# A change to a kernel

A Trainium2 kernel in Tile for eight cores. Each change is traced through the code before it is run; then its result is given, and at the end why.

## The inputs

From the reference program:

~~~python
kernel_name = 'mk_sandwich_d2_jaxref_r8_ad774d'
~~~

The reference program's inputs, by name, type and shape, before any split over the cores:

~~~text
L0_attn_hidden_states: bfloat16 [8, 256, 256]
L0_attn_w_qkv: bfloat16 [256, 768]
L0_attn_b_qkv: bfloat16 [768]
L0_attn_w_proj: bfloat16 [256, 256]
L0_attn_b_proj: bfloat16 [256]
L0_ffn_router_w: bfloat16 [256, 64]
L0_ffn_router_bias: bfloat16 [64]
L0_ffn_wg: bfloat16 [64, 256, 64]
L0_ffn_wu: bfloat16 [64, 256, 64]
L0_ffn_wd: bfloat16 [64, 64, 256]
L0_ffn_swg: bfloat16 [2, 256, 256]
L0_ffn_swu: bfloat16 [2, 256, 256]
L0_ffn_swd: bfloat16 [2, 256, 256]
L1_attn_W_in: bfloat16 [9248, 256]
L1_attn_conv_w: bfloat16 [512, 1, 4]
L1_attn_conv_b: bfloat16 [512]
L1_attn_A_log: bfloat16 [32]
L1_attn_D_param: bfloat16 [512]
L1_attn_dt_bias: bfloat16 [32]
L1_attn_W_out: bfloat16 [256, 512]
L1_ffn_W0: bfloat16 [1024, 256]
L1_ffn_bias0: bfloat16 [1024]
L1_ffn_W1: bfloat16 [256, 1024]
L1_ffn_bias1: bfloat16 [256]
~~~

## The kernel

This version passes the check below.

~~~python
import math
import numpy as np
import ml_dtypes
from concourse import mybir
import concourse.bass as bass
BF = mybir.dt.bfloat16
F32 = mybir.dt.float32
ACTF = mybir.ActivationFunctionType
ALU = mybir.AluOpType
AX = mybir.AxisListType
def input_shard_spec():
    return {"L0_attn_hidden_states": (("core_a", "core_b", "hbm"), None, None)}
def _consts():
    bf = ml_dtypes.bfloat16
    ident = np.eye(128, dtype=np.float32)
    q = np.arange(128)
    mask = np.where(q[None, :] <= q[:, None], 0.0, -1.0e30).astype(np.float32)
    rows = np.zeros((2, 1280), np.float32)
    rows[0, 0:256] = 1.0
    rows[1, 0:256] = np.arange(256)
    slopes = np.float32([2.0 ** (-0.5 * (i + 1)) for i in range(16)])
    for h in range(16):
        r = slopes[h]
        for s in range(3):
            v = np.float32(np.asarray(r, bf))
            rows[0, 256 + 32 * h + 17 + s] = v
            r = np.float32(r - v)
            rows[1, 768 + 32 * h + 17 + s] = 1.0
        rows[0, 768 + 32 * h + 16] = 1.0
    eh = np.zeros((128, 32), np.float32)
    for s in range(3):
        for h in range(32):
            eh[(0, 64, 96)[s] + h, h] = 1.0
    big = np.concatenate([ident, mask, eh], axis=1).astype(bf)
    rows = rows.astype(bf)
    tri = (q[:, None] <= q[None, :]).astype(np.float32)
    tri2 = (q[:, None] > q[None, :]).astype(np.float32)
    return big, rows, np.concatenate([tri, tri2], axis=1).astype(np.float32)
def kernel(tc, ins, outs):
    nc = tc.nc
    out = outs[0]
    PE, V, A, G = nc.tensor, nc.vector, nc.scalar, nc.gpsimd
    cb_np, row_np, tri_np = _consts()
    row_d = nc.inline_tensor(row_np, name="kconst_row")
    cb_d = nc.inline_tensor(cb_np, name="kconst_bf")
    tri_d = nc.inline_tensor(tri_np, name="kconst_f32")
    def bcast(ap1d, n):
        return bass.AP(tensor=ap1d.tensor, offset=ap1d.offset, ap=[[0, 128], [1, n]])
    from contextlib import ExitStack
    with ExitStack() as es:
        wp = es.enter_context(tc.tile_pool(name="wp", bufs=1))
        sp = es.enter_context(tc.tile_pool(name="sp", bufs=2))
        sm = es.enter_context(tc.tile_pool(name="sm", bufs=2))
        rot = es.enter_context(tc.tile_pool(name="rot", bufs=4))
        pw = es.enter_context(tc.tile_pool(name="pw", bufs=4, space=bass.MemoryType.PSUM))
        pp = es.enter_context(tc.tile_pool(name="pp", bufs=1, space=bass.MemoryType.PSUM))
        pa = es.enter_context(tc.tile_pool(name="pa", bufs=2, space=bass.MemoryType.PSUM))
        def wk(dt=F32):
            return pw.tile([128, 512 if dt == F32 else 1024], dt, name="wk", tag="wk")
        def pk(t, dt=F32):
            return pp.tile([128, 512 if dt == F32 else 1024], dt, name=f"pk{t}", tag=f"pk{t}")
        def acc():
            return pa.tile([128, 512], F32, name="acc", tag="acc")
        def warm(ps, n):
            for _ in range(n):
                PE.matmul(ps[:], ident, zer[:, 0:1].broadcast_to([128, 512]), start=True, stop=True, skip_group_check=True)
        x_in = ins["L0_attn_hidden_states"]
        cst = wp.tile([128, 288], BF, name="cst")
        rowc = wp.tile([128, 1280], BF, name="rowc")
        bA = wp.tile([128, 1024], BF, name="bA")
        wqkv = wp.tile([128, 2, 768], BF, name="wqkv")
        va = wp.tile([128, 2, 16, 17], BF, name="va")
        mhalf = wp.tile([128, 1], F32, name="mhalf")
        bB = wp.tile([128, 1824], BF, name="bB")
        zer = wp.tile([128, 272], BF, name="zer")
        wqp = wp.tile([128, 2, 16, 32], BF, name="wqp", tag="at_wqp")
        wkp = wp.tile([128, 2, 16, 32], BF, name="wkp", tag="at_wkp")
        npads = [wp.tile([128, 512], BF, name=f"npad{t}") for t in range(2)]
        xball = wp.tile([128, 2, 256], BF, name="xball")
        xb = [xball[:, t, :] for t in range(2)]
        nc.sync.dma_start(out=xball[:], in_=x_in[0].rearrange("(t p) n -> p t n", t=2))
        nc.sync.dma_start(out=wqkv[:], in_=ins["L0_attn_w_qkv"].rearrange("(k p) n -> p k n", k=2))
        G.memset(mhalf[:], -0.5)
        G.memset(rowc[:], 0.0)
        V.memset(wkp[:], 0.0)
        V.memset(bA[:], 0.0)
        V.memset(wqp[:], 0.0)
        A.dma_start(out=cst[:], in_=cb_d[:, :])
        nc.sync.dma_start(out=rowc[0:2, :], in_=row_d[:, :])
        nc.sync.dma_start(out=bA[0:1, 0:768], in_=ins["L0_attn_b_qkv"].rearrange("(o n) -> o n", o=1))
        nc.sync.dma_start(out=bA[0:1, 768:1024], in_=ins["L0_attn_b_proj"].rearrange("(o n) -> o n", o=1))
        A.preload_act_table_set("exp_and_others")
        V.memset(zer[:], 0.0)
        G.memset(bB[:], 0.0)
        ident, mask, eh = cst[:, 0:128], cst[:, 128:256], cst[:, 256:288]
        posrow, browq, browk = rowc[:, 0:256], rowc[:, 256:768], rowc[:, 768:1280]
        onesrow = rowc[:, 0:128]
        wproj = wp.tile([128, 2, 256], BF, name="wproj")
        nc.sync.dma_start(out=wproj[:], in_=ins["L0_attn_w_proj"].rearrange("(k p) n -> p k n", k=2))
        rw = wp.tile([128, 2, 64], BF, name="rw")
        nc.sync.dma_start(out=rw[:], in_=ins["L0_ffn_router_w"].rearrange("(p k) n -> p k n", k=2))
        rbias = wp.tile([128, 64], BF, name="rbias")
        nc.sync.dma_start(out=rbias[:], in_=bcast(ins["L0_ffn_router_bias"][:], 64))
        alog = wp.tile([128, 32], BF, name="alog")
        nc.sync.dma_start(out=alog[:], in_=bcast(ins["L1_attn_A_log"][:], 32))
        Win = ins["L1_attn_W_in"]
        cw = wp.tile([128, 512, 4], BF, name="cw")
        wvT = wp.tile([128, 2, 512], BF, name="wvT")
        nc.sync.dma_start(out=cw[:].rearrange("p a b -> p (a b)"), in_=bcast(ins["L1_attn_conv_w"][:, :, :].flatten(), 2048))
        nc.sync.dma_start_transpose(out=wvT[:], in_=Win[0:512, :])
        swg = wp.tile([128, 2, 2, 256], BF, name="swg")
        nc.sync.dma_start(out=swg[:], in_=ins["L0_ffn_swg"].rearrange("s (p k) f -> p s k f", k=2))
        swu = wp.tile([128, 2, 2, 256], BF, name="swu")
        nc.sync.dma_start(out=swu[:], in_=ins["L0_ffn_swu"].rearrange("s (p k) f -> p s k f", k=2))
        swd = wp.tile([128, 4, 256], BF, name="swd")
        nc.sync.dma_start(out=swd[:], in_=ins["L0_ffn_swd"].rearrange("s (m p) d -> p (s m) d", p=128))
        NCH = 8
        NTANH = 3
        wg, wu, wd = [], [], []
        for c in range(NCH):
            a = wp.tile([128, 8, 2, 64], BF, name=f"wg{c}")
            nc.sync.dma_start(out=a[:], in_=ins["L0_ffn_wg"][8 * c:8 * c + 8].rearrange("e (p k) f -> p e k f", k=2))
            b = wp.tile([128, 8, 2, 64], BF, name=f"wu{c}")
            nc.sync.dma_start(out=b[:], in_=ins["L0_ffn_wu"][8 * c:8 * c + 8].rearrange("e (p k) f -> p e k f", k=2))
            d = wp.tile([128, 4, 256], BF, name=f"wd{c}")
            nc.sync.dma_start(out=d[:], in_=ins["L0_ffn_wd"][8 * c:8 * c + 8].rearrange("(m e) f d -> (e f) m d", e=2))
            wg.append(a)
            wu.append(b)
            wd.append(d)
        tri = wp.tile([128, 256], F32, name="tri")
        nc.sync.dma_start(out=tri[:], in_=tri_d[:, :])
        Dbc = wp.tile([128, 512], BF, name="Dbc")
        nc.sync.dma_start(out=Dbc[:], in_=bcast(ins["L1_attn_D_param"][:], 512))
        for nm, o, n in (("L1_attn_conv_b", 0, 512), ("L1_attn_dt_bias", 512, 32), ("L1_ffn_bias0", 544, 1024), ("L1_ffn_bias1", 1568, 256)):
            nc.sync.dma_start(out=bB[0:1, o:o + n], in_=ins[nm].rearrange("(o n) -> o n", o=1))
        wgtT = wp.tile([128, 2, 512], BF, name="wgtT")
        nc.sync.dma_start_transpose(out=wgtT[:], in_=Win[512:1024, :])
        wdtT = wp.tile([128, 2, 32], BF, name="wdtT")
        nc.sync.dma_start_transpose(out=wdtT[:], in_=Win[9216:9248, :])
        wBT, wCT = [], []
        for c in range(4):
            a = wp.tile([128, 2, 1024], BF, name=f"wBT{c}", tag=f"wBTt{c}")
            nc.sync.dma_start_transpose(out=a[:], in_=Win[1024 + 1024 * c:2048 + 1024 * c, :])
            b = wp.tile([128, 2, 1024], BF, name=f"wCT{c}")
            nc.sync.dma_start_transpose(out=b[:], in_=Win[5120 + 1024 * c:6144 + 1024 * c, :])
            wBT.append(a)
            wCT.append(b)
        woT = wp.tile([128, 4, 256], BF, name="woT")
        nc.sync.dma_start_transpose(out=woT[:], in_=ins["L1_attn_W_out"][:, :])
        w0T = []
        w1T = []
        for k in range(2):
            a = wp.tile([128, 1, 1024], BF, name=f"w0T{k}")
            nc.sync.dma_start_transpose(out=a[:], in_=ins["L1_ffn_W0"][:, 128 * k:128 * k + 128])
            w0T.append(a[:, 0, :])
            a = wp.tile([128, 4, 256], BF, name=f"w1T{k}")
            nc.sync.dma_start_transpose(out=a[:], in_=ins["L1_ffn_W1"][:, 512 * k:512 * k + 512])
            w1T.append(a)
        qT = wp.tile([128, 4, 256], BF, name="qT", tag="at_qT")
        kT = wp.tile([128, 4, 256], BF, name="kT", tag="at_kT")
        def rstd(mv):
            rs = sm.tile([128, 1], F32, name="rs", tag="rs", bufs=4)
            ve = sm.tile([128, 1], F32, name="ve", tag="ve", bufs=4)
            V.tensor_scalar(ve[:], mv[:, 1:2], 1e-5, None, op0=ALU.add)
            G.tensor_tensor(rs[:], ve[:], mhalf[:], op=ALU.pow)
            return rs
        def stats(src):
            st = sm.tile([128, 6], F32, name="st", tag="st", bufs=4)
            V.bn_stats(out=st[:], in_=src)
            mv = sm.tile([128, 2], F32, name="mv", tag="mv", bufs=4)
            V.bn_aggr(out=mv[:], in_=st[:])
            return mv, rstd(mv)
        def norm(src, dst):
            mv, rs = stats(src)
            V.tensor_scalar(dst, src, mv[:, 0:1], rs[:], op0=ALU.subtract, op1=ALU.mult)
        def post(y, xold, name):
            mv, rs = stats(y)
            tmp = sp.tile([128, 256], F32, name="lnt", tag="lnt")
            V.tensor_scalar(tmp[:], y, mv[:, 0:1], None, op0=ALU.subtract)
            xn = sp.tile([128, 256], F32, name=name, tag="x2" if name == "x2" else "x13")
            V.scalar_tensor_tensor(xn[:], tmp[:], rs[:], xold, op0=ALU.mult, op1=ALU.add)
            return xn
        def transT(t, src_aps, dst, eng, ps=None):
            ps = pk(t, BF) if ps is None else ps
            n = len(src_aps)
            for i, s in enumerate(src_aps):
                PE.transpose(ps[:, 128 * i:128 * i + 128], s, ident)
            o = ps[:, 0:128 * n].rearrange("p (k n) -> p k n", k=n)
            if eng is A:
                A.copy(dst, o)
            else:
                V.tensor_copy(dst, o)
        def v4(ps):
            return ps[:].rearrange("p (a b) -> p a b", a=4)
        wj = wp.tile([128, 4, 2, 512], BF, name="wj")
        aexp = wp.tile([128, 32], F32, name="aexp")
        def attn(t):
            T = slice(128 * t, 128 * t + 128)
            def banks(diag, lhs, rhs):
                bks = [wk() for _ in range(4)]
                if diag:
                    for i in range(4):
                        PE.matmul(v4(bks[i]), lhs, rhs.rearrange("p (o n) -> p o n", o=1).broadcast_to([128, 4, 128]), start=True, stop=True)
                return bks
            if t == 0:
                b1 = banks(True, ident, mask)
            xn = sp.tile([128, 256], BF, name="xn1", tag="xn", bufs=3)
            mv, rs = stats(xb[t])
            yield
            V.tensor_scalar(xn[:], xb[t], mv[:, 0:1], rs[:], op0=ALU.subtract, op1=ALU.mult)
            xT = sp.tile([128, 2, 128], BF, name="x1T", tag="xT", bufs=4)
            transT(t, [xn[:, 0:128], xn[:, 128:256]], xT[:], V)
            yield
            def vproj():
                ps = pk(1 - t)
                for k in range(2):
                    PE.matmul(ps[:, 0:256], xT[:, k, :], wqkv[:, k, 512:768], start=(k == 0), stop=False)
                PE.matmul(ps[:, 0:256], onesrow, bA[:, 512:768], start=False, stop=True)
                A.copy(va[:, t, :, 0:16], ps[:, 0:256].rearrange("p (h d) -> p h d", h=16))
            for (w, br, dst) in ((wkp, browk, kT), (wqp, browq, qT)):
                ps = pk(0 if w is wkp else 1)
                for m in range(4):
                    o = ps[:, 128 * m:128 * m + 128]
                    for k in range(2):
                        PE.matmul(o, w[:, k, 4 * m:4 * m + 4, :], xT[:, k, :], start=(k == 0), stop=False)
                    PE.matmul(o, br[:, 128 * m:128 * m + 128], posrow[:, T], start=False, stop=True)
                A.copy(dst[:, :, T], v4(ps))
                if t == 1 and w is wqp:
                    vproj()
                yield
            mx = []
            blocks = [(kt, i) for kt in range(t + 1) for i in range(4)]
            bks = {}
            def score(n):
                kt, i = blocks[n]
                K = slice(128 * kt, 128 * kt + 128)
                if t == 0:
                    bk = b1[i]
                else:
                    bk = pk(i % 2)
                    if kt == t:
                        warm(bk, 1 if i in (0, 1) else 0)
                        PE.matmul(v4(bk), ident, mask.rearrange("p (o n) -> p o n", o=1).broadcast_to([128, 4, 128]), start=True, stop=True)
                for m in range(4):
                    R = slice(32 * i, 32 * i + 32)
                    PE.matmul(bk[:, 128 * m:128 * m + 128], qT[R, m, T], kT[R, m, K], start=(kt != t), stop=True, skip_group_check=True)
                bks[n] = bk
            def reduce(n):
                kt, i = blocks[n]
                if i == 0:
                    mx.append(sm.tile([128, 4, 4], F32, name="nm", tag="nm"))
                V.tensor_reduce(mx[kt][:, :, i], v4(bks.pop(n)), axis=AX.X, op=ALU.max, negate=True)
            if t == 0:
                for n in range(4):
                    score(n)
                    reduce(n)
                yield
                vproj()
                yield
            else:
                score(0)
                yield
                for n in range(8):
                    if n < 7:
                        score(n + 1)
                    reduce(n)
                    yield
            if t == 0:
                b2 = banks(True, mask, ident)
            npad = npads[t]
            dst = npad[:].rearrange("p (a b) -> p a b", a=16)[:, :, 16]
            if t == 0:
                V.tensor_copy(dst, mx[0][:].rearrange("p a b -> p (a b)"))
            else:
                V.tensor_tensor(dst, mx[0][:].rearrange("p a b -> p (a b)"), mx[1][:].rearrange("p a b -> p (a b)"), op=ALU.min)
            yield
            if t == 1:
                b2 = banks(True, mask, ident)
            ps = pa.tile([128, 1024], BF, name="npT", tag="acc") if t == 0 else pk(1, BF)
            for m in range(4):
                PE.transpose(ps[:, 128 * m:128 * m + 128], npad[:, 128 * m:128 * m + 128], ident)
            q2 = sp.tile([128, 4, 128], BF, name="q2", tag="w1k", bufs=4)
            V.tensor_tensor(q2[:], qT[:, :, T], ps[:, 0:512].rearrange("p (a b) -> p a b", a=4), op=ALU.add)
            yield
            av = acc()
            PE.matmul(av[:, 0:272], ident, zer[:], start=True, stop=True, skip_group_check=True)
            blocks2 = [(kt, i) for kt in range(t, -1, -1) for i in range(4)]
            n = len(blocks2)
            ps_ = {}
            for idx in range(n + 4):
                if idx < n:
                    kt, i = blocks2[idx]
                    K = slice(128 * kt, 128 * kt + 128)
                    bk = b2[i] if kt == t else wk()
                    for m in range(4):
                        R = slice(32 * i, 32 * i + 32)
                        PE.matmul(bk[:, 128 * m:128 * m + 128], kT[R, m, K], q2[R, m, :], start=(kt != t), stop=True, skip_group_check=True)
                    p = rot.tile([128, 4, 128], BF, name="P", tag="P", bufs=5)
                    A.activation(p[:], v4(bk), ACTF.Exp)
                    ps_[idx] = p
                if idx >= 4:
                    kt, i = blocks2[idx - 4]
                    p = ps_.pop(idx - 4)
                    for m in range(4):
                        h = 4 * m + i
                        PE.matmul(av[:, 17 * h:17 * h + 17], p[:, m, :], va[:, kt, h, :], start=False, stop=True, skip_group_check=True)
                if t == 1 and idx == 3:
                    warm(pk(1), 4)
                if t == 1 and idx == 5:
                    warm(pk(1), 2)
                if idx in ((0, 1, 2, 3, 5) if t == 0 else (3, 5, 7)):
                    yield
            yield
            av3 = av[:, 0:272].rearrange("p (h d) -> p h d", h=16)
            ri = sm.tile([128, 16], F32, name="ri", tag="ri")
            V.reciprocal(ri[:], av3[:, :, 16])
            at = sp.tile([128, 256], BF, name="at", tag="at")
            V.tensor_tensor(at[:].rearrange("p (h d) -> p h d", h=16), av3[:, :, 0:16], ri[:].rearrange("p (h o) -> p h o", o=1).broadcast_to([128, 16, 16]), op=ALU.mult)
            yield
            if t == 1:
                warm(pk(1), 2)
            aT = sp.tile([128, 2, 128], BF, name="aT", tag="xT", bufs=4)
            transT(t, [at[:, 0:128], at[:, 128:256]], aT[:], V, wk(BF) if t == 0 else pk(1, BF))
            yield
            y = pk(t)
            for k in range(2):
                PE.matmul(y[:, 0:256], aT[:, k, :], wproj[:, k, :], start=(k == 0), stop=False)
            PE.matmul(y[:, 0:256], onesrow, bA[:, 768:1024], start=False, stop=True)
            mv, rs = stats(y[:, 0:256])
            tmp = sp.tile([128, 256], F32, name="lnt", tag="lnt")
            V.tensor_scalar(tmp[:], y[:, 0:256], mv[:, 0:1], None, op0=ALU.subtract)
            yield
            xn = sp.tile([128, 256], F32, name="x1", tag="x13")
            V.scalar_tensor_tensor(xn[:], tmp[:], rs[:], xb[t], op0=ALU.mult, op1=ALU.add)
            X1[t] = xn
            yield
        def moe(t):
            x1 = X1[t]
            xn = sp.tile([128, 256], BF, name="xn2", tag="xn", bufs=3)
            mv, rs = stats(x1[:])
            if t == 1:
                yield
            V.tensor_scalar(xn[:], x1[:], mv[:, 0:1], rs[:], op0=ALU.subtract, op1=ALU.mult)
            xn_k = xn[:].rearrange("p (n k) -> p k n", k=2)
            xT = sp.tile([128, 2, 128], BF, name="x2T", tag="xT", bufs=4)
            transT(t, [xn_k[:, 0, :], xn_k[:, 1, :]], xT[:], V)
            yield
            lg = pk(t)
            for k in range(2):
                PE.matmul(lg[:, 0:64], xT[:, k, :], rw[:, k, :], start=(k == 0), stop=(k == 1))
            sel = sm.tile([128, 64], F32, name="sel", tag="sel")
            V.tensor_tensor(sel[:], lg[:, 0:64], rbias[:], op=ALU.add)
            m8 = sm.tile([128, 8], F32, name="m8", tag="m8")
            V.max(m8[:], sel[:])
            nmx = sm.tile([128, 1], F32, name="nmx", tag="nmx")
            V.tensor_reduce(nmx[:], lg[:, 0:64], axis=AX.X, op=ALU.max, negate=True)
            ee = sm.tile([128, 64], F32, name="ee", tag="ee")
            A.activation(ee[:], lg[:, 0:64], ACTF.Exp, bias=nmx[:])
            em = sm.tile([128, 64], F32, name="em", tag="em")
            ssum = sm.tile([128, 1], F32, name="ssum", tag="ssum")
            V.scalar_tensor_tensor(em[:], sel[:], m8[:, 3:4], ee[:], op0=ALU.is_ge, op1=ALU.mult, accum_out=ssum[:])
            rsum = sm.tile([128, 1], F32, name="rsum", tag="rsum")
            V.reciprocal(rsum[:], ssum[:])
            cmb = sm.tile([128, 64], F32, name="cmb", tag="cmb")
            V.tensor_scalar(cmb[:], em[:], rsum[:], None, op0=ALU.mult)
            yield
            y = acc()
            order = [NCH] + list(range(NCH))
            hs = {}
            for ci in range(NCH + 2):
                if ci <= NCH:
                    c = order[ci]
                    g, u = wk(), wk()
                    for (ps, w, sw) in ((g, wg, swg), (u, wu, swu)):
                        for k in range(2):
                            rhs = w[c][:, :, k, :] if c < NCH else sw[:, :, k, :]
                            PE.matmul(ps[:], xT[:, k, :], rhs, start=(k == 0), stop=(k == 1))
                    sg = rot.tile([128, 512], BF, name="sg", tag="ra0")
                    gu = rot.tile([128, 512], BF, name="gu", tag="rb")
                    if t == 0 and ci < NTANH:
                        th = rot.tile([128, 512], F32, name="th", tag="th", bufs=1)
                        A.activation(th[:], g[:], ACTF.Tanh, scale=0.5)
                        yield
                        V.scalar_tensor_tensor(sg[:], th[:], 1.0, g[:], op0=ALU.add, op1=ALU.mult)
                        V.scalar_tensor_tensor(gu[:], sg[:], 0.5, u[:], op0=ALU.mult, op1=ALU.mult)
                    else:
                        A.activation(sg[:], g[:], ACTF.Silu)
                        V.tensor_tensor(gu[:], sg[:], u[:], op=ALU.mult)
                    if c < NCH:
                        h = rot.tile([128, 512], BF, name="h", tag="rc")
                        G.tensor_tensor(h[:].rearrange("p (e f) -> p e f", e=8), gu[:].rearrange("p (e f) -> p e f", e=8), cmb[:, 8 * c:8 * c + 8].rearrange("p (e o) -> p e o", o=1).broadcast_to([128, 8, 64]), op=ALU.mult)
                    else:
                        h = gu
                    hs[ci] = h
                if ci > 0:
                    c = order[ci - 1]
                    h = hs.pop(ci - 1)
                    hT = rot.tile([128, 4, 128], BF, name="hT", tag="P", bufs=5)
                    transT(t, [h[:, 128 * j:128 * j + 128] for j in range(4)], hT[:], A if ci % 2 or (t == 0 and ci <= NTANH) else V, wk(BF) if t == 0 and ci < NTANH else None)
                    for j in range(4):
                        rhs = wd[c][:, j, :] if c < NCH else swd[:, j, :]
                        PE.matmul(y[:, 0:256], hT[:, j, :], rhs, start=(ci == 1 and j == 0), stop=(ci == NCH + 1 and j == 3))
                yield
            X2[t] = post(y[:, 0:256], x1[:], "x2")
            yield
        x3T = wp.tile([128, 2, 259], BF, name="x3T")
        BT0 = [wp.tile([128, 8, 128], BF, name=f"BT0_{i}", tag=f"at_{n}") for i, n in enumerate(("wqp", "wkp", "qT", "kT"))]
        mst = {}
        c3s = [wp.tile([128, 128], BF, name=f"c3_{t}") for t in range(2)]
        def mamba(t):
            x2 = X2[t]
            xn = sp.tile([128, 256], BF, name="xn3", tag="xn", bufs=3)
            norm(x2[:], xn[:])
            o0 = 3 + 128 * t
            transT(t, [xn[:, 0:128], xn[:, 128:256]], x3T[:, :, o0:o0 + 128], V)
            xt = [x3T[:, k, o0:o0 + 128] for k in range(2)]
            yield
            dps = pk(t)
            for k in range(2):
                PE.matmul(dps[:, 0:32], xt[k], wdtT[:, k, :], start=(k == 0), stop=False)
            PE.matmul(dps[:, 0:32], onesrow, bB[:, 512:544], start=False, stop=True)
            z = sm.tile([128, 32], F32, name="z", tag="z")
            V.tensor_copy(z[:], dps[:, 0:32])
            vps = pk(t)
            for j in range(4):
                for k in range(2):
                    PE.matmul(vps[:], x3T[:, k, 128 * t + j:128 * t + j + 128], wj[:, j, k, :], start=(j == 0 and k == 0), stop=False)
            PE.matmul(vps[:], onesrow, bB[:, 0:512], start=False, stop=True)
            yield
            gps = wk()
            for k in range(2):
                PE.matmul(gps[:], xt[k], wgtT[:, k, :], start=(k == 0), stop=(k == 1))
            val = sp.tile([128, 512], BF, name="val", tag="val")
            gate = sp.tile([128, 512], BF, name="gate", tag="gate")
            for (ps, dst) in ((vps, val), (gps, gate)):
                if t == 0:
                    A.activation(dst[:], ps[:], ACTF.Silu)
                else:
                    xm = rot.tile([128, 512], F32, name="xm", tag="th", bufs=1)
                    V.tensor_scalar(xm[:], ps[:], -80.0, None, op0=ALU.max)
                    A.activation(xm[:], xm[:], ACTF.Exp, scale=-1.0)
                    A.activation(xm[:], xm[:], ACTF.Ln, bias=1.0)
                    A.activation(xm[:], xm[:], ACTF.Exp, scale=-1.0)
                    V.tensor_tensor(dst[:], ps[:], xm[:], op=ALU.mult)
            ab = sm.tile([128, 32], F32, name="ab", tag="ab")
            A.activation(ab[:], z[:], ACTF.Abs)
            yield
            stt = {}
            def proj(g):
                c, o = g // 2, 512 * (g % 2)
                bp, cp = wk(), wk()
                for (ps, w) in ((bp, wBT), (cp, wCT)):
                    for j in range(4):
                        for k in range(2):
                            PE.matmul(ps[:, 128 * j:128 * j + 128], w[c][:, k, o + 128 * j:o + 128 * j + 128], xt[k], start=(k == 0), stop=(k == 1))
                if t == 0:
                    BT = BT0[g // 2][:, 4 * (g % 2):4 * (g % 2) + 4, :]
                else:
                    BT = rot.tile([128, 4, 128], BF, name="BT", tag="BT", bufs=3)[:]
                A.copy(BT, v4(bp))
                CT = rot.tile([128, 4, 128], BF, name="CT", tag=f"ra{t}", bufs=4 - t)
                A.copy(CT[:], v4(cp))
                stt[g] = (BT, CT)
            if t == 0:
                A.preload_act_table_set("natural_log_exp_and_others")
            e1 = sm.tile([128, 32], F32, name="e1", tag="e1")
            A.activation(e1[:], ab[:], ACTF.Exp, scale=-1.0)
            proj(0)
            l1 = sm.tile([128, 32], F32, name="l1", tag="l1")
            A.activation(l1[:], e1[:], ACTF.Ln, bias=1.0)
            dt = sm.tile([128, 32], F32, name="dt", tag="dt")
            V.scalar_tensor_tensor(dt[:], z[:], 0.0, l1[:], op0=ALU.max, op1=ALU.add)
            ld = sm.tile([128, 4, 32], F32, name="ld", tag="ld")
            V.scalar_tensor_tensor(ld[:], dt[:].rearrange("p (o h) -> p o h", o=1).broadcast_to([128, 4, 32]), -1.0, aexp[:].rearrange("p (o h) -> p o h", o=1).broadcast_to([128, 4, 32]), op0=ALU.mult, op1=ALU.mult)
            cps = pk(t)
            PE.matmul(cps[:, 128:256], ld[:].rearrange("p a h -> p (a h)"), tri[:, 0:128], start=True, stop=True)
            PE.matmul(cps[:, 0:32], tri[:, 0:128], ld[:, 0, :], start=True, stop=True)
            PE.matmul(cps[:, 32:64], tri[:, 128:256], ld[:, 0, :], start=True, stop=True)
            c3 = c3s[t]
            V.tensor_copy(c3[:], cps[:, 128:256])
            r1 = sm.tile([128, 128], F32, name="r1", tag="r1", bufs=1)
            V.tensor_tensor(r1[64:128, :], cps[64:128, 128:256], c3[64:128, :], op=ALU.subtract)
            cum = sm.tile([128, 64], F32, name="cum", tag="cum")
            V.tensor_copy(cum[:], cps[:, 0:64])
            V.tensor_copy(c3[64:128, :], r1[64:128, :])
            V.tensor_tensor(c3[96:128, :], r1[96:128, :], c3[96:128, :], op=ALU.subtract)
            yield
            cms = {}
            def cmask(g):
                cm = rot.tile([128, 4, 128], F32, name="cm", tag=f"cm{t}", bufs=1)
                G.affine_select(cm[:], cum[:, 4 * g:4 * g + 4].rearrange("p (h o) -> p h o", o=1).broadcast_to([128, 4, 128]), [[0, 4], [1, 128]], ALU.is_ge, 1.0e30, base=0, channel_multiplier=-1)
                cms[g] = cm
            if t == 0:
                cmask(0)
            proj(1)
            dv = sp.tile([128, 512], BF, name="dv", tag="w1k", bufs=4)
            G.tensor_tensor(dv[:], val[:], Dbc[:], op=ALU.mult)
            if t == 0:
                es0 = sm.tile([128, 32], F32, name="es0", tag="es0")
                A.activation(es0[:], cum[:, 32:64], ACTF.Exp)
                vs = wp.tile([128, 512], BF, name="vs")
                V.tensor_tensor(vs[:].rearrange("p (h d) -> p h d", h=32), val[:].rearrange("p (h d) -> p h d", h=32), es0[:].rearrange("p (h o) -> p h o", o=1).broadcast_to([128, 32, 16]), op=ALU.mult)
                mst["vs"] = vs
            else:
                ec = sm.tile([128, 32], F32, name="ec", tag="ec")
                A.activation(ec[:], cum[:, 0:32], ACTF.Exp)
                ge = sp.tile([128, 512], BF, name="ge", tag="ge", bufs=1)
                G.tensor_tensor(ge[:].rearrange("p (h d) -> p h d", h=32), gate[:].rearrange("p (h d) -> p h d", h=32), ec[:].rearrange("p (h o) -> p h o", o=1).broadcast_to([128, 32, 16]), op=ALU.mult)
            yield
            if t == 1:
                cmask(0)
            Y = acc()
            PE.matmul(Y[:], ident, dv[:], start=True, stop=True, skip_group_check=True)
            Mos = []
            Ls = {}
            yTs = []
            parts = ((0, 256), (256, 128), (384, 128))
            ygs = {}
            def part(q):
                c0, w = parts[q]
                C = slice(c0, c0 + w)
                yg = sp.tile([128, 256], BF, name="yg", tag="yg")
                if t == 0:
                    V.tensor_tensor(yg[:, 0:w], Y[:, C], gate[:, C], op=ALU.mult)
                else:
                    y1 = sp.tile([128, 256], F32, name="y1", tag="y1", bufs=1)
                    V.tensor_tensor(y1[:, 0:w], Yo[:, C], ge[:, C], op=ALU.mult)
                    y2 = sp.tile([128, 256], F32, name="y2", tag="y2", bufs=1)
                    V.tensor_tensor(y2[:, 0:w], Y[:, C], gate[:, C], op=ALU.mult)
                    V.tensor_tensor(yg[:, 0:w], y1[:, 0:w], y2[:, 0:w], op=ALU.add)
                ygs[q] = yg
            def partT(q):
                n = parts[q][1] // 128
                yg = ygs.pop(q)
                yT = sp.tile([128, 2, 128], BF, name="yT", tag="yT", bufs=4)
                transT(t, [yg[:, 128 * i:128 * i + 128] for i in range(n)], yT[:, 0:n, :], V, wk(BF))
                yTs.extend(yT[:, i, :] for i in range(n))
            for gi in range(9):
                if gi < 8:
                    g = gi
                    db = pk(t)
                    for j in range(4):
                        h = 4 * g + j
                        PE.matmul(db[:, 128 * j:128 * j + 128], eh[:, h:h + 1].broadcast_to([128, 128]), c3[:], start=True, stop=True)
                    df = rot.tile([128, 4, 128], F32, name="df", tag="df", bufs=2)
                    V.tensor_tensor(df[:], v4(db), cms.pop(g)[:], op=ALU.subtract)
                    if g + 1 < 8:
                        cmask(g + 1)
                    L = rot.tile([128, 4, 128], BF, name="L", tag="rb")
                    A.activation(L[:], df[:], ACTF.Exp)
                    Ls[g] = L
                if gi > 0:
                    g = gi - 1
                    BT, CT = stt.pop(g)
                    L = Ls.pop(g)
                    cbp = wk()
                    for j in range(4):
                        PE.matmul(cbp[:, 128 * j:128 * j + 128], BT[:, j, :], CT[:, j, :], start=True, stop=True)
                    M = rot.tile([128, 4, 128], BF, name="M", tag="P", bufs=5)
                    V.tensor_tensor(M[:], v4(cbp), L[:], op=ALU.mult)
                    if t == 1:
                        cop = wk()
                        for j in range(4):
                            PE.matmul(cop[:, 128 * j:128 * j + 128], BT0[g // 2][:, 4 * (g % 2) + j, :], CT[:, j, :], start=True, stop=True)
                        Mo = rot.tile([128, 4, 128], BF, name="Mo", tag="rc")
                        Mos.append((g, Mo))
                        if g % 2 == 1 or g == 6:
                            A.copy(Mo[:], v4(cop))
                        else:
                            V.tensor_copy(Mo[:], v4(cop))
                    for j in range(4):
                        h = 4 * g + j
                        PE.matmul(Y[:, 16 * h:16 * h + 16], M[:, j, :], val[:, 16 * h:16 * h + 16], start=False, stop=True, skip_group_check=True)
                    if t == 1 and gi == 3:
                        Yo = acc()
                        PE.matmul(Yo[:], ident, zer[:, 0:1].broadcast_to([128, 512]), start=True, stop=True, skip_group_check=True)
                    while t == 1 and gi >= 3 and Mos:
                        g, Mo = Mos.pop(0)
                        for j in range(4):
                            h = 4 * g + j
                            PE.matmul(Yo[:, 16 * h:16 * h + 16], Mo[:, j, :], mst["vs"][:, 16 * h:16 * h + 16], start=False, stop=True, skip_group_check=True)
                if gi + 2 < 8:
                    proj(gi + 2)
                if gi >= 7:
                    partT(gi - 7)
                if gi in (6, 7):
                    part(gi - 6)
                yield
            part(2)
            partT(2)
            yo = pk(t)
            for i in range(4):
                PE.matmul(yo[:, 0:256], yTs[i], woT[:, i, :], start=(i == 0), stop=(i == 3))
            X3[t] = post(yo[:, 0:256], x2[:], "x3")
            yield
        every = [wp.tile([128, 8, 256], BF, name=f"every{t}", tag=f"wBTt{t}") for t in range(2)]
        mine = wp.tile([128, 2, 256], BF, name="mine")
        def ffn(t):
            x3 = X3[t]
            xn = sp.tile([128, 256], BF, name="xn4", tag="xn", bufs=3)
            norm(x3[:], xn[:])
            xT = sp.tile([128, 2, 128], BF, name="x4T", tag="xT", bufs=4)
            transT(t, [xn[:, 0:128], xn[:, 128:256]], xT[:], V)
            hT = []
            yield
            for g in range(2):
                ps = wk()
                for j in range(4):
                    n = 4 * g + j
                    o = ps[:, 128 * j:128 * j + 128]
                    for k in range(2):
                        PE.matmul(o, w0T[k][:, 128 * n:128 * n + 128], xT[:, k, :], start=(k == 0), stop=False)
                    PE.matmul(o, bB[:, 544 + 128 * n:544 + 128 * n + 128], onesrow, start=False, stop=True)
                hh = rot.tile([128, 4, 128], BF, name="hT", tag="P", bufs=5)
                A.activation(hh[:], v4(ps), ACTF.Gelu)
                hT.append(hh)
                yield
            y = pk(t)
            for n in range(8):
                PE.matmul(y[:, 0:256], hT[n // 4][:, n % 4, :], w1T[n // 4][:, n % 4, :], start=(n == 0), stop=False)
            PE.matmul(y[:, 0:256], onesrow, bB[:, 1568:1824], start=False, stop=True)
            if t == 0:
                warm(wk(), 6)
            yield
            mv, rs = stats(y[:, 0:256])
            tmp = sp.tile([128, 256], F32, name="lnt", tag="lnt")
            V.tensor_scalar(tmp[:], y[:, 0:256], mv[:, 0:1], None, op0=ALU.subtract)
            V.scalar_tensor_tensor(mine[:, t, :], tmp[:], rs[:], x3[:], op0=ALU.mult, op1=ALU.add)
            yield
        X1, X2, X3 = {}, {}, {}
        def run(g, n=1000):
            for _ in range(n):
                if next(g, "end") == "end":
                    return
        gens = {"a": [attn(0), attn(1)], "m": [moe(0), moe(1)], "s": [mamba(0), mamba(1)], "f": [ffn(0), ffn(1)]}
        def go(spec):
            for w in spec.split():
                run(gens[w[0]]["AB".index(w[1])], int(w[2:] or 1))
        ET = mybir.EngineType
        with tc.manual_schedule(engines={ET.Activation, ET.Pool, ET.DVE}):
            go("aA1 aB1 aA1")
            for k in range(2):
                V.tensor_copy(wkp[:, k, :, 0:16], wqkv[:, k, 256:512].rearrange("p (h d) -> p h d", h=16))
                A.mul(wqp[:, k, :, 0:16], wqkv[:, k, 0:256].rearrange("p (h d) -> p h d", h=16), 1.0 / 16.0)
            V.tensor_copy(browk[0:1].rearrange("p (h c) -> p h c", h=16)[:, :, 0:16], bA[0:1, 256:512].rearrange("p (h d) -> p h d", h=16))
            A.mul(browq[0:1].rearrange("p (h c) -> p h c", h=16)[:, :, 0:16], bA[0:1, 0:256].rearrange("p (h d) -> p h d", h=16), 1.0 / 16.0)
            G.memset(va[:], 1.0)
            for t in range(2):
                G.memset(npads[t][:], 0.0)
            G.memset(x3T[:, :, 0:3], 0.0)
            A.activation(aexp[:], alog[:], ACTF.Exp)
            go("aB1 aA2 aB1")
            for j in range(4):
                for k in range(2):
                    G.tensor_tensor(wj[:, j, k, :], wvT[:, k, :], cw[:, :, j], op=ALU.mult)
        with tc.manual_schedule(engines={ET.Activation, ET.Pool, ET.DVE, ET.PE}):
            go("aA1 aB1 aA1 aB1 aA1 aB1 aA1 aB1 aA2 aB1 aA2 aB1 aA1 aB1 aA1 aA1 aB1 aA1 aB1 aB1 aB1 aA1 aB1 aA1 aB1 mA1 aB1")
            go("mA1 aB1 mA1 aB3 mA1 aB1 mA1 aB1 mB1 mA1 mA1 mB1 mB1 mA1 mB1")
        with tc.manual_schedule(engines={ET.Activation}):
            go("mA1 mB1 mA1 mB1 mA1 mB1 mA1 mB1 mA1 mB1 mA1 mB1 mA2 sA1 mB9 sA3")
        go("sA1 sB1 sA1 sB1 sA2 sB1 sA1 sB1 sA1 sB1 sA1 sB1 sA1 sB1 sA1 sB1 sA2 sB1 fA1 sB3")
        with tc.manual_schedule(engines={ET.Activation}):
            go("sB1")
        with tc.manual_schedule(engines={ET.Activation, ET.DVE, ET.PE}):
            go("sB1 fA1 sB1 fA2 fB1 fA9 fB9")
        with tc.collective(replica_groups=[list(range(8))], shared_outs=[every[0][:], every[1][:]], sems=2) as cc:
            s0, s1 = cc.sems
            for t, s in ((0, s0), (1, s1)):
                cc.remote_dma_broadcast_einops(every[t][:], mine[:, t], remote_sem=s, repeat="R p f -> S p R f")
            for t, s in ((0, s0), (1, s1)):
                cc.wait_inc(s, 16, acquire=[every[t][:]])
        for t in range(2):
            nc.sync.dma_start(out=out[:, 128 * t:128 * t + 128, :].rearrange("r p f -> p r f"), in_=every[t][:])
~~~

## The check

Each version is built for the chip and then run in the instruction-level simulator with its race detector on. The run must end, and the outputs must be finite and agree with the reference within bounds. A version can fail by a data race, a semaphore race, a deadlock, NaN or inf, wrong values, a read of memory that it has not written, or a refusal by the build. The simulator fills memory that was never written with NaN and refuses most reads of bytes that still belong to an earlier tile. Tile gives a tile its slot at its first write; tiles of one tag take their slots in the order in which the code first writes them, while other ready work may be reordered; a deadlock over slots is found when the kernel is built. The race detector takes semaphore waits and drains, with what follows from them, as order. Queue order serves between TensorE's matmuls and transposes, except in the row-tile case below; on another engine it does not order a compute instruction's write after an earlier compute instruction's read, whatever the distance. It also counts as data races, when nothing orders them, two engines on one PSUM bank and 32-partition quadrant, reads included; two matmuls from different row tiles of one tiling mode into one bank and quadrant; and two Pool instructions in which different Q7 cores both read or both write the same 16 partitions, the cores being counted from each operand's start partition. A wait on an engine's compute instruction covers its earlier compute instructions. Most reads of SBUF or PSUM bytes last written under another tensor's name are refused, padding included.

## Change 1, to the kernel above

~~~diff
--- before.py
+++ after.py
@@ -55,6 +55,7 @@
         pw = es.enter_context(tc.tile_pool(name="pw", bufs=4, space=bass.MemoryType.PSUM))
         pp = es.enter_context(tc.tile_pool(name="pp", bufs=1, space=bass.MemoryType.PSUM))
         pa = es.enter_context(tc.tile_pool(name="pa", bufs=2, space=bass.MemoryType.PSUM))
+        drp = es.enter_context(tc.tile_pool(name="drp", bufs=1, space=bass.MemoryType.DRAM))
         def wk(dt=F32):
             return pw.tile([128, 512 if dt == F32 else 1024], dt, name="wk", tag="wk")
         def pk(t, dt=F32):
@@ -406,6 +407,8 @@
         x3T = wp.tile([128, 2, 259], BF, name="x3T")
         BT0 = [wp.tile([128, 8, 128], BF, name=f"BT0_{i}", tag=f"at_{n}") for i, n in enumerate(("wqp", "wkp", "qT", "kT"))]
         mst = {}
+        GD = (4, 0)
+        cds = [drp.tile([32, 128], F32, name=f"cd{t}") for t in range(2)]
         c3s = [wp.tile([128, 128], BF, name=f"c3_{t}") for t in range(2)]
         def mamba(t):
             x2 = X2[t]
@@ -421,6 +424,46 @@
             PE.matmul(dps[:, 0:32], onesrow, bB[:, 512:544], start=False, stop=True)
             z = sm.tile([128, 32], F32, name="z", tag="z")
             V.tensor_copy(z[:], dps[:, 0:32])
+            def prelude():
+                if t == 0:
+                    A.preload_act_table_set("natural_log_exp_and_others")
+                ab = sm.tile([128, 32], F32, name="ab", tag="ab")
+                A.activation(ab[:], z[:], ACTF.Abs)
+                e1 = sm.tile([128, 32], F32, name="e1", tag="e1")
+                A.activation(e1[:], ab[:], ACTF.Exp, scale=-1.0)
+                l1 = sm.tile([128, 32], F32, name="l1", tag="l1")
+                A.activation(l1[:], e1[:], ACTF.Ln, bias=1.0)
+                dt = sm.tile([128, 32], F32, name="dt", tag="dt")
+                V.scalar_tensor_tensor(dt[:], z[:], 0.0, l1[:], op0=ALU.max, op1=ALU.add)
+                ld = sm.tile([128, 4, 32], F32, name="ld", tag="ld")
+                V.scalar_tensor_tensor(ld[:], dt[:].rearrange("p (o h) -> p o h", o=1).broadcast_to([128, 4, 32]), -1.0, aexp[:].rearrange("p (o h) -> p o h", o=1).broadcast_to([128, 4, 32]), op0=ALU.mult, op1=ALU.mult)
+                cps = pk(t)
+                PE.matmul(cps[:, 0:32], tri[:, 0:128], ld[:, 0, :], start=True, stop=True)
+                if t == 0:
+                    PE.matmul(cps[:, 128:256], ld[:].rearrange("p a h -> p (a h)"), tri[:, 0:128], start=True, stop=True)
+                    PE.matmul(cps[:, 32:64], tri[:, 128:256], ld[:, 0, :], start=True, stop=True)
+                    c3 = c3s[t]
+                    V.tensor_copy(c3[:], cps[:, 128:256])
+                    r1 = sm.tile([128, 128], F32, name="r1", tag="r1", bufs=1)
+                    V.tensor_tensor(r1[64:128, :], cps[64:128, 128:256], c3[64:128, :], op=ALU.subtract)
+                else:
+                    PE.matmul(cps[0:32, 128:256], ld[:, 0, :], tri[:, 0:128], start=True, stop=True)
+                cT = sm.tile([128, 128], F32, name="cT", tag="cT", bufs=1)
+                V.tensor_copy(cT[0:32, :], cps[0:32, 128:256])
+                nc.sync.dma_start(out=cds[t][:], in_=cT[0:32, :])
+                dbs = {}
+                for g in range(GD[t], 8):
+                    dbs[g] = wp.tile([128, 512], F32, name=f"db{t}_{g}", tag=f"{('wu', 'wg')[t]}{g}")
+                    nc.sync.dma_start(out=dbs[g][:], in_=cds[t][4 * g:4 * g + 4, :].rearrange("(o h) i -> o (h i)", o=1).broadcast_to([128, 512]))
+                cum = sm.tile([128, 64], F32, name="cum", tag="cum")
+                V.tensor_copy(cum[:, 0:64 - 32 * t], cps[:, 0:64 - 32 * t])
+                if t == 0:
+                    V.tensor_copy(c3[64:128, :], r1[64:128, :])
+                    V.tensor_tensor(c3[96:128, :], r1[96:128, :], c3[96:128, :], op=ALU.subtract)
+                return cum, dbs, (c3 if t == 0 else None)
+            if t == 1:
+                cum, dbs, c3 = prelude()
+                yield
             vps = pk(t)
             for j in range(4):
                 for k in range(2):
@@ -442,8 +485,6 @@
                     A.activation(xm[:], xm[:], ACTF.Ln, bias=1.0)
                     A.activation(xm[:], xm[:], ACTF.Exp, scale=-1.0)
                     V.tensor_tensor(dst[:], ps[:], xm[:], op=ALU.mult)
-            ab = sm.tile([128, 32], F32, name="ab", tag="ab")
-            A.activation(ab[:], z[:], ACTF.Abs)
             yield
             stt = {}
             def proj(g):
@@ -462,28 +503,8 @@
                 A.copy(CT[:], v4(cp))
                 stt[g] = (BT, CT)
             if t == 0:
-                A.preload_act_table_set("natural_log_exp_and_others")
-            e1 = sm.tile([128, 32], F32, name="e1", tag="e1")
-            A.activation(e1[:], ab[:], ACTF.Exp, scale=-1.0)
+                cum, dbs, c3 = prelude()
             proj(0)
-            l1 = sm.tile([128, 32], F32, name="l1", tag="l1")
-            A.activation(l1[:], e1[:], ACTF.Ln, bias=1.0)
-            dt = sm.tile([128, 32], F32, name="dt", tag="dt")
-            V.scalar_tensor_tensor(dt[:], z[:], 0.0, l1[:], op0=ALU.max, op1=ALU.add)
-            ld = sm.tile([128, 4, 32], F32, name="ld", tag="ld")
-            V.scalar_tensor_tensor(ld[:], dt[:].rearrange("p (o h) -> p o h", o=1).broadcast_to([128, 4, 32]), -1.0, aexp[:].rearrange("p (o h) -> p o h", o=1).broadcast_to([128, 4, 32]), op0=ALU.mult, op1=ALU.mult)
-            cps = pk(t)
-            PE.matmul(cps[:, 128:256], ld[:].rearrange("p a h -> p (a h)"), tri[:, 0:128], start=True, stop=True)
-            PE.matmul(cps[:, 0:32], tri[:, 0:128], ld[:, 0, :], start=True, stop=True)
-            PE.matmul(cps[:, 32:64], tri[:, 128:256], ld[:, 0, :], start=True, stop=True)
-            c3 = c3s[t]
-            V.tensor_copy(c3[:], cps[:, 128:256])
-            r1 = sm.tile([128, 128], F32, name="r1", tag="r1", bufs=1)
-            V.tensor_tensor(r1[64:128, :], cps[64:128, 128:256], c3[64:128, :], op=ALU.subtract)
-            cum = sm.tile([128, 64], F32, name="cum", tag="cum")
-            V.tensor_copy(cum[:], cps[:, 0:64])
-            V.tensor_copy(c3[64:128, :], r1[64:128, :])
-            V.tensor_tensor(c3[96:128, :], r1[96:128, :], c3[96:128, :], op=ALU.subtract)
             yield
             cms = {}
             def cmask(g):
@@ -538,12 +559,15 @@
             for gi in range(9):
                 if gi < 8:
                     g = gi
-                    db = pk(t)
-                    for j in range(4):
-                        h = 4 * g + j
-                        PE.matmul(db[:, 128 * j:128 * j + 128], eh[:, h:h + 1].broadcast_to([128, 128]), c3[:], start=True, stop=True)
                     df = rot.tile([128, 4, 128], F32, name="df", tag="df", bufs=2)
-                    V.tensor_tensor(df[:], v4(db), cms.pop(g)[:], op=ALU.subtract)
+                    if g in dbs:
+                        G.tensor_tensor(df[:], dbs[g][:].rearrange("p (a b) -> p a b", a=4), cms.pop(g)[:], op=ALU.subtract)
+                    else:
+                        db = pk(t)
+                        for j in range(4):
+                            h = 4 * g + j
+                            PE.matmul(db[:, 128 * j:128 * j + 128], eh[:, h:h + 1].broadcast_to([128, 128]), c3[:], start=True, stop=True)
+                        V.tensor_tensor(df[:], v4(db), cms.pop(g)[:], op=ALU.subtract)
                     if g + 1 < 8:
                         cmask(g + 1)
                     L = rot.tile([128, 4, 128], BF, name="L", tag="rb")
@@ -658,7 +682,7 @@
             go("mA1 aB1 mA1 aB3 mA1 aB1 mA1 aB1 mB1 mA1 mA1 mB1 mB1 mA1 mB1")
         with tc.manual_schedule(engines={ET.Activation}):
             go("mA1 mB1 mA1 mB1 mA1 mB1 mA1 mB1 mA1 mB1 mA1 mB1 mA2 sA1 mB9 sA3")
-        go("sA1 sB1 sA1 sB1 sA2 sB1 sA1 sB1 sA1 sB1 sA1 sB1 sA1 sB1 sA1 sB1 sA2 sB1 fA1 sB3")
+        go("sA1 sB1 sA1 sB1 sA1 sB1 sA2 sB1 sA1 sB1 sA1 sB1 sA1 sB1 sA1 sB1 sA1 sB1 sA2 sB1 fA1 sB3")
         with tc.manual_schedule(engines={ET.Activation}):
             go("sB1")
         with tc.manual_schedule(engines={ET.Activation, ET.DVE, ET.PE}):
~~~

### Trace

1. Hunks in order.
 - New DRAM pool `drp`, bufs=1.
 - `GD = (4, 0)` and two DRAM tiles `cds[t]`, [32,128] F32.
 - `prelude()` collects the Abs/Exp/Ln/dt/ld/cps/cum chain. It adds `cT` (tag `cT`, bufs=1), a store of `cT[0:32]` to `cds[t]`, and broadcast loads into `dbs[g]` under tags `wu4..wu7` (t=0) and `wg0..wg7` (t=1). For t=1 it runs before `vps` and has its own yield.
 - The old Abs line and the old chain are removed; t=0 calls `prelude()` before `proj(0)`.
 - In the gi loop, `df` comes from Pool when `g in dbs`, otherwise from PE and VectorE as before.
 - The `go` string gains one `sA1 sB1`.

2. Schedule counts. `mamba(0)` yields 15 times: transpose, vps, val, prelude, dv, nine gi steps, final. `sA1` and `sA3` use 4. The new string has 1+1+1+2+5·1+2 = 12, so 16 calls; the extra one meets the generator's end, and `X3[0]` exists before `fA1`. `mamba(1)` now yields 16 times: ten `sB1`, `sB3`, then 1+1+1 = 16. `X3[1]` is set before `fB1`.

3. Does the data keep its meaning? For t=1, `PE.matmul(cps[0:32, 128:256], ld[:, 0, :], tri[:, 0:128]...)` has lhsT [128,32] and rhs [128,128], giving the cumulative sum per head h and column i. For t=0 the four copies of ld put heads 0–31 on rows 0–31, so the same slice serves. `cds[t][4 * g:4 * g + 4, :]` is 4·128 = 512 contiguous elements, broadcast with step 0 over 128 partitions: column 128j+i holds head 4g+j at i. The removed one-hot matmul with `eh` produced the same row from three bf16 parts. `cm` keeps `cum[p,h]` for i ≥ p and 1e30 elsewhere, so `df` is unchanged up to rounding. g=0, 3 (t=0) take the old path; g=4, 7 and all of t=1 take Pool.

4. Unwritten bytes? For t=1 only `cum[:, 0:32]` is written. Its readers are `cmask`, up to column 4·7+4 = 32, and `ec`, `cum[:, 0:32]`; `es0` reads 32:64 only in the t=0 branch. `c3` is None for t=1, but `dbs` has keys 0..7 there, so the `else` branch is never entered. Only `cT[0:32]` is written and only that part is read.

5. Slots of `dbs`. `wu`/`wg` tiles are 8·2·64·2 = 2048 bytes and `dbs` 512·4 = 2048. `wg{c}` has no tag argument; with bufs=1 a tag taken from variable `a` would make all eight held weights share one slot, so the given name must be the tag. Are all moe reads traced before the first db write? `moe(1)` has 3+10+1 = 14 yields; it gets 4, then 6, then `mB9`, which precedes `sA3`, where `prelude()` of t=0 runs. The new loads wait for the release by PE reads. SP has no later load that those reads need, so no cycle forms there.

6. The DRAM round trip. A DMA that reads what an earlier DMA on the same queue wrote is not ordered after it by the queue; the Trainium skill's DMA page says the reader must wait on the first DMA's completion semaphore. `cds[t]` is a pool tile, so its write and reads are tracked and the loads get that wait. `cT` with bufs=1: the t=1 copy waits for the t=0 store to finish reading.

7. Pool operands. `G.tensor_tensor(df[:], dbs[g]..., cms.pop(g)[:])` touches SBUF only, F32, all from partition 0, so each core keeps to its 16 partitions. Is the reuse of `cm{t}` (bufs=1) a race, now that reader and next writer are both Pool? Previously VectorE read it. The new slot depends on the release of the old tile, which depends on its accessor. The printed `xm` (tag `th`, bufs=1) already has the same form: VectorE reads it in `V.tensor_tensor(dst[:], ps[:], xm[:]...)` and VectorE writes the next one. A tracked wait orders both.

8. PSUM. For t=1, `pk(1)` goes dps, cps, vps; each is read by VectorE before the next takes the bank. `start=True` clears bits over the bank, but no cps group accumulates across another. K=128 throughout, so row tiles do not mix. `acc`: Y(0) is released in A15; `Yo` of t=1 is first written at its gi=3, step B10, traced after it. Two slots suffice.

9. Activation tables. Abs now follows the preload; the skill's ScalarE page lists abs among the fillers of every set. The Silu of t=0 comes a step earlier.

10. SBUF in bytes, 32-byte padding.
 - `wp`: 34496 up to `swd`, 49152 for the expert weights, 63264 for the rest = 146912.
 - `sp` 25088, `rot` 33792.
 - `sm` 6912 before, 7424 with `cT` (512).
 - Before: 212704. After: 213216.
 - 208 KiB is 212992, which the skill's SBUF page gives only as approximate.

 The sum exceeds that by 224. However, `c3_1` (256 bytes) is now never written, since `c3 = c3s[t]` runs only for t=0, and a tile takes its slot at its first write. Without it the sum is 212960, 32 bytes below. `es0` and `ec` each have one live tile for two counted buffers, which may leave a further 256 bytes. The exact limit and accounting are not in the printed lines.

11. Weighing. Values, counts, waits and slots close. The riskiest new access is the broadcast load from `cds[t]` into a recycled weight slot; the tracked DRAM tile and `mB9` before `sA3` close it. The space sum remains a narrow possibility of a build refusal. The forecast is a pass, with refusal for space next.

Verdict before the run: it passes the check (chance of passing: 69 in 100).

### Result

The version was refused by the build.

~~~text
ValueError: Not enough space for pool "rot" with 33 kb per partition, max_allocated=0 in MemoryType.SB. There was 32.625 kb per partition left
Pool allocated at kernel.py:63
~~~

## Trying a fix

Step 10 of the trace already found this fault: the 512 bytes of `cT` take the sum to 213216. The message's pool "rot" wants 33 kb, 33792 bytes, against 32.625 kb, 33408 bytes, left: 384 short. That fits a limit of 212832 with `c3_1` still counted.

~~~diff
--- before.py
+++ after.py
@@ -449,5 +449,5 @@
                 else:
                     PE.matmul(cps[0:32, 128:256], ld[:, 0, :], tri[:, 0:128], start=True, stop=True)
-                cT = sm.tile([128, 128], F32, name="cT", tag="cT", bufs=1)
+                cT = sp.tile([128, 128], F32, name="cT", tag="y1", bufs=1)
                 V.tensor_copy(cT[0:32, :], cps[0:32, 128:256])
                 nc.sync.dma_start(out=cds[t][:], in_=cT[0:32, :])
~~~

`cT` moves into the one 1024-byte slot of `y1`, so the sum returns to 212704, the total of the passing kernel. Both `cT` tiles are first written before any `y1`, which only `part` of mamba(1) writes; each waits for the store before it, and no store waits for a later `y1`. The risk left is a second fault hidden by the refusal, in the DRAM round trip or the Pool subtraction. A pass is likelier. Chance of passing: 76 in 100.

The patched version passed the check.

The pass confirms that sharing the slot of `y1` brings `rot` back within the space; the patched version was not run on a chip. The patch cures the fault and keeps the whole change. It gives up the separate buffer: the first `y1` now waits until the second `cT` has been stored. "each waits for the store before it" does not hold for the first `cT`, which has none. The unused `c3_1` still takes 256 bytes.

## Why change 1 failed

The code and the message decide it: in each pool the tags, each at its largest tile times `bufs`, are summed, and all the SBUF pools together must fit one partition. `cT` counts in full although only rows 0–31 are used. The `dbs` tiles reuse 2048-byte tags and `cds` lies in DRAM. Before the change only a margin of 128 bytes protected these lines, by the same count.

On a chip. The build refuses this version, so no program exists and nothing reaches a chip.

The trace in hindsight. Step 10 went wrong. Its full sum was right by recount and already 224 bytes above 212992. It then subtracted `c3_1` because "a tile takes its slot at its first write", and held a further 256 bytes possible for `es0` and `ec`. That rule says when a tile gets its slot, not how much a pool reserves.

The message speaks against leaving out `c3_1`. The step's `wp`, `sp` and `sm` come to 179424 undeducted, and with the space left that makes the limit 160 bytes below 208 KiB; the printed lines do not explain the 160. Without `c3_1` the same sum would put the limit at 212576, below the 212704 of the kernel that passed, so `c3_1` was counted. The runs do not settle `es0` and `ec`, whose tags both passing versions have too. The step also noted that the SBUF page gives 208 KiB only as approximate, yet passed the version on 32 bytes.

Step 9's remark that the Silu of t=0 comes a step earlier holds if it means earlier than the preload. The change itself leaves that Silu in its place and moves the Abs of t=0 behind the preload. Step 11 ranked refusal second. The patched version passed with the round trip through `cds`, the Pool subtraction and the schedule counts as the change wrote them.

To carry over. When a change adds a pool tag to a kernel whose SBUF sum is within a few hundred bytes of the limit, count every tag as size times `bufs`, and take nothing off for tiles never written or buffers never filled. An undeducted sum already above the approximate 208 KiB calls for a forecast of refusal.
